# A change to a kernel

A Trainium2 kernel in raw Bass. Each change is traced through the code before it is run; then its result is given, and at the end why.

## The inputs

From the reference program:

~~~python
kernel_name = 'mk_xattn_ffn_d1_seqx_r8_5c8827'
~~~

The reference program's inputs, by name, type and shape:

~~~text
x: float32 [1, 1024, 128]
ctx_1024: float32 [1, 6404, 128]
L0_xattn_w_cq: float32 [128]
L0_xattn_b_cq: float32 []
L0_xattn_w_c: float32 [128]
L0_xattn_b_c: float32 []
L0_xattn_w_q: float32 [128]
L0_xattn_b_q: float32 []
L0_xattn_W_l: float32 [128, 512]
L0_xattn_b_l: float32 [128]
L0_ffn_wr: float32 [128, 8]
L0_ffn_br: float32 [8]
L0_ffn_w1: float32 [8, 128, 512]
L0_ffn_b1: float32 [8, 512]
L0_ffn_w2: float32 [8, 512, 128]
L0_ffn_b2: float32 [8, 128]
~~~

## The kernel

This version passes the check below. Parts that the changes do not touch are left out, as marked.

~~~python
import concourse.bass as bass
from concourse import mybir
from contextlib import ExitStack
import math
F32 = mybir.dt.float32
F16 = mybir.dt.float16
I32 = mybir.dt.int32
ACT = mybir.ActivationFunctionType
ALU = mybir.AluOpType
AX = mybir.AxisListType
P = 128
def build(nc, x, ctxT, w3, b3, wlT, b_l, wr, br, w1, b1, w2, b2, out):
    N, D = x.shape
    Q = ctxT.shape[1]
    E, _, F = w1.shape
    T = N // P
    QT = -(-Q // P)
    QP = QT * P
    FC = F // P
    CH = 512
    NCH = -(-Q // CH)
    GR = 2 * CH
    NG = -(-Q // GR)
    TW = GR // P
    TAILP = QP - (NG - 1) * GR
    QE = Q - (NG - 1) * GR
    GS = 16.0
    LIFT = 14 * math.log(2.0)
# ... lines 29 to 39 stand in the diff
    RING = 3
    FILLS = -(-NB // RING)
    BATCHES = ((0, 3), (3, 7), (7, 11), (11, NB))
    XRE = E * F + (F + D) + (F + D) // 2
    AHEAD = 5
    SLOTS = 8
    PARTS = 4
    BANKS = 3
# ... lines 48 to 53 left out
    with es:
        def sb(name, shape, dt=F32):
            return es.enter_context(nc.sbuf_tensor(name, shape, dt))
        def sem(name):
            return es.enter_context(nc.semaphore(name))
        tri = sb("tri", [P, E, E])
# ... lines 60 to 62 left out
        wp = sb("wp", [P, 4, E * F], F16)
# ... lines 64 to 67 left out
        S = sb("S", [P, SLOTS, GR])
# ... lines 69 to 78 left out
        ones = sb("ones", [P, P])
# ... lines 80 to 82 left out
        before = sb("before", [P, P], F16)
        ones16 = sb("ones16", [P, P], F16)
        stageT = sb("stageT", [P, Q])
# ... lines 86 to 103 left out
        eb = sb("eb", [P, T])
        es1 = sb("es1", [P, 1])
        warm = sb("warm", [P, 3])
        Bi = sb("Bi", [P, 1])
        q2c = sb("q2c", [P, 1])
# ... lines 109 to 122 stand in the diff
        qT_flat = qT[:, :, :, :].rearrange("p n a w -> p (n a w)")
        aT, caT = qT_flat[:, 0:2 * N].bitcast(F32), qT_flat[:, 2 * N:4 * N].bitcast(F32)
        pay = qT_flat[:, 4 * N:4 * N + 2 * T * ROW].bitcast(F32).rearrange("p (t w) -> p t w", w=ROW)
        at = [0]
        late = S[:, 3:SLOTS, :].rearrange("p s w -> p (s w)")
        def carve(n, dt=F32):
            at[0] += n
# ... lines 130 to 146 stand in the diff
        x2n = pay[:, :, 0:D]
# ... lines 148 to 158 stand in the diff
        psS = [es.enter_context(nc.psum_tensor(f"psS{i}", [P, GR], F32)) for i in range(BANKS)]
        psX = es.enter_context(nc.psum_tensor("psX", [P, CH], F32))
        psO = es.enter_context(nc.psum_tensor("psO", [P, CH], F32))
        psA = [psO, psX]
        x_landed = sem("x_landed")
# ... lines 164 to 211 left out
        x2n_ready = sem("x2n_ready")
# ... lines 213 to 216 left out
        chosen_ready = sem("chosen_ready")
        ranks_in_psum = sem("ranks_in_psum")
        dve_chain = sem("dve_chain")
        route_consts = sem("route_consts")
# ... lines 221 to 226 left out
        tokens_ready = sem("tokens_ready")
        experts_ready = sem("experts_ready")
        pos_ready = sem("pos_ready")
        rows_sent = sem("rows_sent")
        rows_landed = [sem(f"rows_landed{g}") for g in range(len(BATCHES))]
        rest_landed = [sem(f"rest_landed{g}") for g in range(len(BATCHES))]
        block_w_landed = [sem(f"block_w_landed{k}") for k in range(WSLOTS)]
        chosen_rows = sem("chosen_rows")
        xT_in_psum = sem("xT_in_psum")
        xT_high = sem("xT_high")
        xT_low = sem("xT_low")
        h_in_psum = sem("h_in_psum")
        h_high = sem("h_high")
        h_full = sem("h_full")
        h_low = sem("h_low")
        y_in_psum = sem("y_in_psum")
        y_part = sem("y_part")
        y_ready = sem("y_ready")
# ... lines 245 to 261 stand in the diff
        aT_psum = [psS[2][:, 0:CH], psS[2][:, CH:GR], psS[2][:, CH:GR], psO[:, 0:P]]
        z_psum = [psS[0][:, 0:CH], psS[1][:, 0:CH], psO[:, P:P + D]]
        x2T_psum = [psS[2][:, 0:CH], psS[2][:, CH:GR]]
# ... lines 265 to 270 stand in the diff
        def columns(n):
            w = cols(n, GR)[1] - n * GR
            buf = qT[:, n, :, :] if n < NG - 1 else qTend[:, :, :]
            return buf[:, 0, 0:w], buf[:, 1, 0:w]
        def rows_of(n):
            k = len(tiles(n))
# ... lines 277 to 296 left out
        def block_w(b):
            k = b % WSLOTS
            return spare[k // (WSLOTS // 2)][:, k % (WSLOTS // 2) * 4 * F:(k % (WSLOTS // 2) + 1) * 4 * F]\
                .rearrange("p (a f) -> p a f", f=F)
        @block.sync
        def _(sp):
            sp.dma_start(x_sb[:, :, :], x.rearrange("(t p) d -> p t d", p=P)).then_inc(x_landed, 16)
            for n in range(NG):
                a, b = cols(n, GR)
                sp.dma_start(stageT[:, a:b], ctxT[:, a:b]).then_inc(qT_landed[n], 16)
            sp.dma_start(blr[:, :], b_l.rearrange("(o d) -> o d", o=1).broadcast_to([P, D])).then_inc(late_landed, 16)
            sp.dma_start(brs[:, :], br.rearrange("(o d) -> o d", o=1).broadcast_to([P, E])).then_inc(late_landed, 16)
            sp.dma_start(wrs[:, :], wr).then_inc(late_landed, 16)
            sp.dma_start(wl[:, :, :], wlT.rearrange("(k p) o -> p k o", p=P)).then_inc(late_landed, 16)
            for n in (0, 2, 1, 3, 5, 4, 6):
                sp.wait_ge(qTh_ready, n + 1)
                if n in DVE_LOW:
                    sp.wait_ge(qTl_ready, DVE_LOW.index(n) + 1)
                else:
                    sp.wait_ge(qTl_pool_ready, POOL_LOW.index(n) + 1)
                src, dst = rows_of(n)
                sp.dma_start_transpose(dst, src).then_inc(qn_landed[n], 16)
            def transpose(t, e):
                wait_low(sp, t, e)
                if t > 0:
                    sp.wait_ge(pv_done, (t - 1) * NG + e + 1)
                src, _, _, dst = piece(t, e)
                sp.dma_start_transpose(dst, src).then_inc(pT_landed[e], 16)
# ... lines 325 to 328 left out
            def load_w2(k):
                n = E // H
                sp.dma_start(stageT[:, k * WC:(k + 1) * WC].rearrange("p (e k d) -> p e k d", k=FC, d=D),
                             w2[k * n:(k + 1) * n].rearrange("e (k p) d -> p e k d", p=P)).then_inc(w_landed[H + k], 16)
# ... lines 333 to 335 left out
            for r in (0, 32):
                sp.dma_start(b12f[r:r + E, 0:F], b1).then_inc(b12_landed, 16)
                sp.dma_start(b12f[r:r + E, F:F + D], b2).then_inc(b12_landed, 16)
            for e in range(1, NG):
                transpose(0, e)
            sp.dma_start(x_re, x.rearrange("(t p) d -> p t d", p=P)).then_inc(x_re_landed, 16)
# ... lines 342 to 350 left out
            sp.wait_ge(empty_ready, 2)
            for k in range(FILLS):
                k0, k1 = k * RING, min((k + 1) * RING, NB)
                sp.dma_start(xs[k0 * P:k1 * P, :].rearrange("(k p) w -> p k w", p=P),
                             empty[:, :].unsqueeze(1).broadcast_to([P, k1 - k0, ROW])).then_inc(slots_emptied, 16)
            expert_reg = [sp.alloc_register(f"expert{j}") for j in range(NB)]
            sp.wait_ge(w_low, T)
            sp.wait_ge(experts_ready, 1)
            sp.reg_load(expert_reg[0:FIRST], bexp[0:1, 0:FIRST])
# ... lines 360 to 366 stand in the diff
                sp.dma_start(rows[:, s0:s1, a:b],
# ... lines 368 to 397 stand in the diff
            nc.gpsimd.memset(ones[:, :], 1.0).then_inc(consts_ready, 1)
            pool.wait_ge(consts_ready, 2)
            nc.gpsimd.affine_select(out=idf[:, :], in_=idf[:, :], compare_op=ALU.not_equal, fill=1.0, base=0,
                                    pattern=[[-1, P]], channel_multiplier=1).then_inc(consts_ready, 1)
            nc.gpsimd.memset(qTend[:, :, :], 0.0).then_inc(consts_ready, 1)
            nc.gpsimd.memset(Ptail[:, :, :], 0.0).then_inc(consts_ready, 1)
            for n in POOL_LOW:
                pool.wait_ge(qTh_ready, n + 1)
                hi, lo = columns(n)
                for a in range(0, GR, CHUNK):
                    r = slice(a, a + CHUNK)
                    last = nc.gpsimd.tensor_tensor(lo[:, r], stageT[:, n * GR + a:n * GR + a + CHUNK], hi[:, r],
                                                   ALU.subtract)
# ... lines 411 to 414 left out
            def then(ins):
                step[0] += 1
                ins.then_inc(route_consts, 1)
                pool.wait_ge(route_consts, step[0])
            def numbers(dst, n, pattern, base=0):
# ... lines 420 to 426 stand in the diff
                                         pattern=[[1, E], [-1, E]], channel_multiplier=0))
            then(nc.gpsimd.memset(ones16[:, :], 1.0))
            then(nc.gpsimd.affine_select(out=before[:, :], in_=ones16[:, :], compare_op=ALU.is_gt, fill=0.0, base=0,
                                         pattern=[[1, P]], channel_multiplier=-1))
            then(nc.gpsimd.iota(token[:, :], pattern=[[P, T]], base=0, channel_multiplier=1))
            then(nc.gpsimd.tensor_copy(row_no[:, :], token[:, 0:1]))
            then(nc.gpsimd.tensor_scalar(row_no[32:64, :], row_no[32:64, :], -32.0, None, ALU.add))
            def low_piece(t, e):
                pool.wait_ge(high_done, t * NG + e + 1)
                _, hi, lo, _ = piece(t, e)
# ... lines 437 to 442 left out
            nc.gpsimd.tensor_scalar(g32[:, CH:N], cT[:, CH:N], vecs16[:, 0:1], vecs16[:, 1:2], ALU.mult,
                                    ALU.add).then_inc(late_g_ready, 1)
            pool.wait_ge(late_g_ready, 1)
            nc.gpsimd.tensor_copy(gh[:, CH:N], g32[:, CH:N]).then_inc(late_gh_ready, 1)
            pool.wait_ge(late_gh_ready, 1)
            nc.gpsimd.tensor_tensor(gl[:, CH:N], g32[:, CH:N], gh[:, CH:N], ALU.subtract).then_inc(late_gl_ready, 1)
            low_piece(0, 3)
            pool.wait_ge(b12_landed, 64)
            then(nc.gpsimd.memset(b12[:, :], 0.0))
            then(nc.gpsimd.tensor_copy(b12[0:E, :], b12f[0:E, :]))
            then(nc.gpsimd.tensor_copy(b12t[32:32 + E, :], b12f[32:32 + E, :]))
            nc.gpsimd.tensor_tensor(b12[32:32 + E, :], b12f[32:32 + E, :], b12t[32:32 + E, :],
                                    ALU.subtract).then_inc(b12_ready, 1)
            pool.wait_ge(b12_ready, 1)
            nc.gpsimd.memset(empty[:, :], 0.0).then_inc(empty_ready, 1)
# ... lines 458 to 467 stand in the diff
                pool.wait_ge(w_landed[n], 16)
                if n == H:
                    pool.wait_ge(w_low, H)
                for a in range(0, WC, CHUNK):
                    last = nc.gpsimd.tensor_copy(parts[:, 0, at + a:at + a + CHUNK], src[:, a:a + CHUNK])
                last.then_inc(w_high, 1)
                pool.wait_ge(w_high, n + 1)
                for a in range(0, WC, CHUNK):
                    last = nc.gpsimd.tensor_tensor(parts[:, 1, at + a:at + a + CHUNK], src[:, a:a + CHUNK],
                                                   parts[:, 0, at + a:at + a + CHUNK], ALU.subtract)
# ... lines 478 to 481 left out
            nc.gpsimd.tensor_tensor(x_re, x_re, blr[:, :].unsqueeze(1).broadcast_to([P, T, D]),
                                    ALU.add).then_inc(x_re_ready, 1)
# ... lines 484 to 486 left out
                low_piece(t, 3)
                for n in splits[t]:
                    split(n)
            for e in (1, 3, 5):
# ... lines 491 to 506 stand in the diff
                                        oob_is_err=False).then_inc(y_landed, 16)
            pool.wait_ge(y_landed, 16 * NB)
        @block.scalar
        def _(act):
# ... lines 511 to 516 left out
            nc.scalar.activation(warm[:, 0:1], ones[:, 0:1], ACT.Sqrt)
            deviation(1, 0, H)
            for n in range(NG):
# ... lines 520 to 523 left out
                nc.scalar.copy(columns(n)[0], stageT[:, a:b]).then_inc(qTh_ready, 1)
            act.wait_ge(cT_in_psum, 1)
            act.wait_ge(g_ready, 2)
            nc.scalar.copy(cT[:, 0:CH], cT_psum[0][:, :]).then_inc(cT_ready, 1)
# ... lines 528 to 533 left out
            nc.scalar.copy(cT[:, CH:N], cT_psum[1][:, :]).then_inc(cT_ready, 1)
# ... lines 535 to 539 left out
            def high(t, e):
# ... lines 541 to 548 left out
                _, hi, _, _ = piece(t, e)
                nc.scalar.copy(hi, slot(t, e)).then_inc(high_done, 1)
# ... lines 551 to 562 left out
            for t in range(H, TA):
                nc.scalar.activation(x2n[:, t, :], x1[:, t, :], ACT.Identity, bias=sc1[:, t:t + 1],
                                     scale=rstd[:, t:t + 1]).then_inc(x2n_act_ready, 1)
            for g, (a, b) in enumerate(((0, H), (H, TA))):
                act.wait_ge(x2T_in_psum, g + 1)
                nc.scalar.copy(x2T[:, a * P:b * P], x2T_psum[g][:, 0:(b - a) * P]).then_inc(x2T_ready, 1)
# ... lines 569 to 576 stand in the diff
                act.wait_ge(xT_in_psum, g + 1)
                nc.scalar.copy(xTp[:, 0, s0:s1, :], psXT[g % 2][:, 0:(s1 - s0) * P].rearrange("p (b w) -> p b w", w=P))\
                    .then_inc(xT_high, 1)
            def hidden(b):
                i = b % RING
                act.wait_ge(h_in_psum, b + 1)
                if b >= RING:
                    act.wait_ge(y_in_psum, b - RING + 1)
# ... lines 585 to 591 stand in the diff
                hidden(b)
        @block.vector
        def _(dve):
            chain = [0]
            def link(ins):
                chain[0] += 1
                ins.then_inc(dve_chain, 1)
                dve.wait_ge(dve_chain, chain[0])
# ... lines 600 to 607 left out
            def variance(t0, t1):
                r = slice(t0, t1)
                nc.vector.tensor_scalar(sc2[:, r], mv[:, r, 1], EPS, None, ALU.add).then_inc(var_ready, 1)
# ... lines 611 to 619 left out
            def normalise(src, dst, t0, t1, done):
                variance(t0, t1)
                deviation(t0, t1)
                for t in range(t0, t1):
                    nc.vector.tensor_scalar(dst[:, t, :], src[:, t, :], mv[:, t, 0:1], rstd[:, t:t + 1],
                                            ALU.subtract, ALU.mult).then_inc(done, 1)
# ... lines 626 to 629 left out
            nc.vector.tensor_scalar(vecs16[:, :], vecs[:, 0:2], GS, None, ALU.mult).then_inc(vecs16_ready, 1)
            dve.wait_ge(vecs16_ready, 1)
            nc.vector.tensor_copy(b3r[:, :], b3s[:, :].broadcast_to([3, T])).then_inc(g_ready, 1)
# ... lines 633 to 636 left out
            nc.vector.tensor_tensor(gl[:, 0:CH], g32[:, 0:CH], gh[:, 0:CH], ALU.subtract).then_inc(g_ready, 1)
            def low_qT(n):
# ... lines 639 to 641 left out
                nc.vector.tensor_tensor(lo, stageT[:, a:b], hi, ALU.subtract).then_inc(qTl_ready, 1)
            def scores(u, n):
                dve.wait_ge(scores_in_psum, u * NG + n + 1)
                past = u * (NG - 1) + n - SLOTS
                if past == -1:
                    dve.wait_ge(c_late_ready, T - H)
# ... lines 648 to 657 left out
            def row_max(u):
                dve.wait_ge(scores_out, (u + 1) * NG)
                nc.vector.tensor_reduce(out=mx[:, u:u + 1], in_=mxp[:, :], axis=AX.X, op=ALU.max).then_inc(max_parts, 1)
                dve.wait_ge(max_parts, u + 1)
                nc.vector.tensor_scalar(negb[:, u:u + 1], mx[:, u:u + 1], -1.0, LIFT,
                                        ALU.mult, ALU.add).then_inc(negb_ready, 1)
            def low(t, e):
# ... lines 665 to 667 left out
                _, hi, lo, _ = piece(t, e)
                nc.vector.tensor_tensor(lo, slot(t, e), hi, ALU.subtract).then_inc(low_done, 1)
            def attended(t):
                acc = psA[t % 2]
                nc.vector.tensor_reduce(out=Ls[:, :], in_=Lp[:, t * NG:(t + 1) * NG], axis=AX.X,
                                        op=ALU.add).then_inc(o_small, 1)
# ... lines 674 to 677 left out
                nc.vector.tensor_scalar(otmp[:, :], acc[:, 0:D], Li[:, :], None, ALU.mult).then_inc(o_small, 1)
                dve.wait_ge(o_small, 3 * t + 3)
                nc.vector.scalar_tensor_tensor(out=a_sb[:, t * D:(t + 1) * D], in0=acc[:, D:2 * D],
                                               scalar=Li[:, :], in1=otmp[:, :], op0=ALU.mult,
                                               op1=ALU.add).then_inc(o_out, 1)
# ... lines 683 to 690 left out
            nc.vector.scalar_tensor_tensor(out=sc1[:, H:T], in0=mv[:, H:T, 0], scalar=-1.0, in1=rstd[:, H:T],
                                           op0=ALU.mult, op1=ALU.mult).then_inc(shift_ready, 1)
# ... lines 693 to 698 left out
            for u in range(1, T):
# ... lines 700 to 708 left out
                if u == 1:
                    dve.wait_ge(row_term_in_psum, 1)
                    nc.vector.tensor_copy(row_term[:, :], psX[:, 0:T]).then_inc(row_term_ready, 1)
            low(T - 2, NG - 1)
            def transposed(g):
# ... lines 714 to 718 left out
                nc.vector.tensor_tensor(caT[:, a:b], aT[:, a:b], cT[:, a:b], ALU.mult).then_inc(caT_ready, 1)
# ... lines 720 to 730 left out
            nc.vector.tensor_reduce(out=m1[:, :], in_=Mrow[:, :], axis=AX.X, op=ALU.max).then_inc(m1_ready, 1)
# ... lines 732 to 734 left out
            nc.vector.tensor_reduce(out=m2[:, :], in_=psS[1][0:1, 0:P], axis=AX.X, op=ALU.max).then_inc(m2_ready, 1)
            transposed(0)
            dve.wait_ge(top_in_psum, 1)
            nc.vector.tensor_scalar(nM[:, :], psS[0][:, CH:CH + 1], -1.0, None, ALU.mult).then_inc(nM_ready, 1)
# ... lines 739 to 745 left out
            nc.vector.scalar_tensor_tensor(out=wc2[:, :], in0=wl[:, 3, :], scalar=q2c[:, :], in1=wl[:, 0, :],
                                           op0=ALU.mult, op1=ALU.add).then_inc(wc2_ready, 1)
# ... lines 748 to 756 left out
            nc.vector.scalar_tensor_tensor(out=sc1[:, H:TA], in0=mv[:, H:TA, 0], scalar=-1.0, in1=rstd[:, H:TA],
                                           op0=ALU.mult, op1=ALU.mult).then_inc(shift_ready, 1)
            for t in range(H):
                nc.vector.tensor_scalar(x2n[:, t, :], x1[:, t, :], mv[:, t, 0:1], rstd[:, t:t + 1],
                                        ALU.subtract, ALU.mult).then_inc(x2n_ready, 1)
            attended(T - 1)
            transposed(3)
            iob = iota_e[:, :].unsqueeze(1)
            def best(logits, t0, t1):
                n, r = t1 - t0, slice(t0, t1)
                io = iob.broadcast_to([P, n, E])
                logit = logits.rearrange("p (t e) -> p t e", e=E)
                link(nc.vector.tensor_reduce(out=rmx[:, r], in_=logit, axis=AX.X, op=ALU.max))
                link(nc.vector.tensor_tensor(cand[:, r, :], logit,
                                             rmx[:, r].unsqueeze(2).broadcast_to([P, n, E]), ALU.is_lt))
                link(nc.vector.scalar_tensor_tensor(out=cand[:, r, :], in0=cand[:, r, :], scalar=float(E), in1=io,
                                                    op0=ALU.mult, op1=ALU.add))
                link(nc.vector.tensor_reduce(out=rmx[:, r], in_=cand[:, r, :], axis=AX.X, op=ALU.min))
                return io, rmx[:, r].unsqueeze(2).broadcast_to([P, n, E])
# ... lines 776 to 786 stand in the diff
                                         nblk[:, :].unsqueeze(1).broadcast_to([P, E, E]), ALU.mult))
# ... lines 788 to 808 stand in the diff
                nc.vector.tensor_tensor(xTp[:, 1, s0:s1, :],
                                        psXT[g % 2][:, 0:(s1 - s0) * P].rearrange("p (b w) -> p b w", w=P),
                                        xTp[:, 0, s0:s1, :], ALU.subtract).then_inc(xT_low, 1)
            def hidden_low(b):
                i = b % RING
                dve.wait_ge(h_full, b + 1)
                nc.vector.tensor_tensor(hp[:, i, 1, :], hf[:, i, :], hp[:, i, 0, :], ALU.subtract).then_inc(h_low, 1)
# ... lines 816 to 841 stand in the diff
                if b >= 1:
                    finish_half(b - 1)
# ... lines 844 to 855 stand in the diff
            def turn_c(h):
                for t in range(h * H, (h + 1) * H):
                    if h == 0:
                        pe.wait_ge(c_ready, t + 1)
                    else:
                        pe.wait_ge(c_late_ready, t - H + 1)
                    last = nc.tensor.transpose(cT_psum[h][:, (t - h * H) * P:(t - h * H + 1) * P], c_sb[:, t, :],
# ... lines 863 to 865 left out
            def scores(u, c):
# ... lines 867 to 870 left out
                dst = bank(u, n)[:, (c % 2) * CH:(c % 2) * CH + b - a]
# ... lines 872 to 904 left out
            for c in range(NCH):
                if c % 2 == 0 and c // 2 in DVE_LOW:
                    pe.wait_ge(qTl_ready, DVE_LOW.index(c // 2) + 1)
                elif c % 2 == 0:
                    pe.wait_ge(qTl_pool_ready, POOL_LOW.index(c // 2) + 1)
# ... lines 910 to 933 left out
            def linear_a(g):
# ... lines 935 to 939 left out
                for t in range(t0, t1):
                    k = t // H if t < T - 1 else 2
                    dst = z_psum[k][:, (t - GROUPS[k][0]) * D:(t - GROUPS[k][0] + 1) * D]
                    r = slice(t * P, (t + 1) * P)
                    nc.tensor.matmul(dst, aT[:, r], wl[:, 1, :], start=(t == GROUPS[k][0]), stop=False,
                                     skip_group_check=True)
# ... lines 946 to 953 left out
            def turn_x2():
                for g, (t0, t1) in enumerate(((0, H), (H, TA))):
                    if g == 0:
                        pe.wait_ge(x2n_ready, H)
                    else:
                        pe.wait_ge(x2n_act_ready, TA - H)
# ... lines 960 to 963 left out
            def router():
                pe.wait_ge(late_landed, 16 * NLATE)
                nc.tensor.matmul(router_psum.rearrange("p (t e) -> p t e", e=E), ones[0:1, :],
                                 brs[0:1, :].unsqueeze(1).broadcast_to([1, TA, E]), start=True, stop=False,
                                 skip_group_check=True)
# ... lines 969 to 985 left out
            nc.tensor.transpose(psS[1][0:1, 0:P], m1[:, :], idf[:, :]).then_inc(m1T_in_psum, 1)
# ... lines 987 to 1004 left out
                weighted(T - 1, e)
            turn_x2()
            turn_a(3)
            router()
# ... lines 1009 to 1015 stand in the diff
                                 oneh[:, t, :].unsqueeze(1).broadcast_to([P, TA - 1 - t, E]),
                                 start=False, stop=(t == TA - 2), skip_group_check=True)
# ... lines 1018 to 1061 stand in the diff
            def down(b):
                i = b % RING
                if b >= RING:
                    pe.wait_ge(y_ready, b - RING + 1)
                pe.wait_ge(h_high, b + 1)
                for f in range(FC):
                    nc.tensor.matmul(psY[i].rearrange("p (a d) -> p a d", a=2), hp[:, i, 0, f * P:(f + 1) * P],
                                     weights(b)[:, 2:4, f * P:(f + 1) * P],
                                     start=(f == 0), stop=False, skip_group_check=True)
                nc.tensor.matmul(psY[i][:, 0:D], bias_rows(b), b12[:, F:F + D], start=False, stop=False, skip_group_check=True)
                pe.wait_ge(h_low, b + 1)
                for f in range(FC):
                    last = nc.tensor.matmul(psY[i][:, 0:D], hp[:, i, 1, f * P:(f + 1) * P],
                                            weights(b)[:, 2, f * P:(f + 1) * P],
                                            start=False, stop=(f == FC - 1), skip_group_check=True)
                last.then_inc(y_in_psum, 1)
# ... lines 1078 to 1096 stand in the diff
    import concourse.bacc as _bacc
    from concourse import mybir as _mybir
    from concourse.bass_utils import run_bass_kernel_spmd as _run
    a = {k: _np.asarray(v) for k, v in inputs.items()}
    arrays = {
        "in_x": a["x"][0],
        "in_ctxT": a["ctx_1024"][0].T,
        "in_w3": _np.stack([a["L0_xattn_w_cq"], a["L0_xattn_w_q"], a["L0_xattn_w_c"]], axis=1),
# ... lines 1105 to 1122 left out
~~~

## The check

Each version is built for the chip and then run in the instruction-level simulator with its race detector on. The run must end, and the outputs must be finite and agree with the reference within bounds. A version can fail by a data race, a semaphore race, a deadlock, NaN or inf, wrong values, a read of memory that it has not written, or a refusal by the build. The simulator fills memory that was never written with NaN and refuses most reads of bytes that still belong to an earlier tile.

## Change 1, to the kernel above

~~~diff
--- before.py
+++ after.py
@@ -29,11 +29,10 @@
     EPS = 1e-5
     WC = E * F // (T // 2)
     TA = T - 1
-    NB = TA + E - 1
-    NBLK = E + NB
-    ROUTE_CONSTS = 19
+    NB = T + E - 1
+    ROUTE_CONSTS = 16
     WSLOTS = 12
-    FIRST = 2
+    FIRST = 4
     NSMALL, NLATE = 2, 4
     ROW = 2 * D + 1
     NOWHERE = 1 << 20
@@ -109,14 +108,13 @@
         wrs = sb("wrs", [P, E])
         brs = sb("brs", [P, E])
         iota_e = sb("iota_e", [P, E])
-        kedge = sb("kedge", [P, E, TA])
+        kedge = sb("kedge", [P, E, T])
         slot_no = sb("slot_no", [P, NB, E])
         row_no = sb("row_no", [P, 1])
         token = sb("token", [P, T], I32)
         wc2 = gh[:, 0:2 * D].bitcast(F32)
         x_re = stageT[:, XRE:XRE + N].rearrange("p (t d) -> p t d", d=D)
         b12 = stageT[:, XRE + N:XRE + N + (F + D) // 2].bitcast(F16)
-        pick = stageT[:, E * F:E * F + E * P // 2].bitcast(F16).rearrange("p (e w) -> p e w", w=P)
         empty = stageT[:, E * F + E * P // 2:E * F + E * P // 2 + ROW]
         ints = stageT[:, XRE - NB * E:XRE].bitcast(I32)
         w1raw = w2p[:, :, :].rearrange("p a n -> p (a n)").bitcast(F32)
@@ -130,17 +128,19 @@
             got = late[:, at[0] - n:at[0]]
             return got.bitcast(dt) if dt != F32 else got
         rows = carve(NB * ROW).rearrange("p (b w) -> p b w", w=ROW)
-        more = carve(E * TA).rearrange("p (a b) -> p a b", b=TA)
+        more = carve(E * T).rearrange("p (a b) -> p a b", b=T)
         below = carve(E * E).rearrange("p (a b) -> p a b", b=E)
         rank = carve(TA * E).rearrange("p (a b) -> p a b", b=E)
         cand = carve(T * E).rearrange("p (a b) -> p a b", b=E)
-        mask = carve(E)
-        chosen = carve(NB // 2, F16)
+        chosen = carve((NB + 1) // 2, F16)
         past = carve(NB * E).rearrange("p (a b) -> p a b", b=E)
-        oneh = carve(TA * E // 2, F16).rearrange("p (a b) -> p a b", b=E)
+        hit = carve(NB * E).rearrange("p (a b) -> p a b", b=E)
+        oneh = carve(T * E // 2, F16).rearrange("p (a b) -> p a b", b=E)
         nblk, sblk, eblk = carve(E), carve(E), carve(E)
-        posf, rmx, bexpf = carve(TA), carve(T), carve(NB)
-        pos, bexp = carve(TA, I32), carve(NB, I32)
+        nall, extra, ahead, shift = carve(E), carve(E), carve(E), carve(E)
+        place, over, opened, worth = carve(E), carve(E), carve(E), carve(E)
+        posf, rmx, bexpf, fix = carve(T), carve(T), carve(NB), carve(NB)
+        pos, bexp, bexp_all = carve(T, I32), carve(NB, I32), carve(NB, I32)
         parts_ring = Phl[:, :, :, :].rearrange("p r a w -> p (r a w)")
         spare = [PT[:, :, :].rearrange("p j c -> p (j c)"), qn[:, :, :].rearrange("p j d -> p (j d)")]
         hp = parts_ring[:, 0:RING * 2 * F].rearrange("p (r a f) -> p r a f", r=RING, a=2)
@@ -148,11 +148,10 @@
         x1 = pay[:, :, D:2 * D]
         x2T = S[:, 0, :]
         hf = parts_ring[:, RING * 2 * F:RING * 4 * F].bitcast(F32).rearrange("p (r f) -> p r f", f=F)
-        xTp = S[:, 1:3, :].rearrange("p r w -> p (r w)")[:, 0:(NB + 1) * P].bitcast(F16)\
+        xTp = S[:, 1:3, :].rearrange("p r w -> p (r w)")[:, 0:NB * P].bitcast(F16)\
             .rearrange("p (a b w) -> p a b w", a=2, w=P)
         yf = stageT[:, 0:NB * D].rearrange("p (b d) -> p b d", d=D)
         yt = stageT[:, NB * D:(NB + RING) * D].rearrange("p (r d) -> p r d", d=D)
-        y7 = stageT[:, (NB + RING) * D:(NB + RING + E) * D].rearrange("p (e d) -> p e d", d=D)
         x_sb = S[:, SLOTS - 1, :].rearrange("p (t d) -> p t d", d=D)
         b12f = stageT[0:40, E * F:E * F + F + D]
         b12t = stageT[0:40, E * F + F + D:E * F + F + D + (F + D) // 2].bitcast(F16)
@@ -245,17 +244,16 @@
         y_landed = sem("y_landed")
         x7T_in_psum = sem("x7T_in_psum")
         x7T_ready = sem("x7T_ready")
-        x7T_high = sem("x7T_high")
-        x7T_low = sem("x7T_low")
         router7_in_psum = sem("router7_in_psum")
-        mask_ready = sem("mask_ready")
-        out7_landed = sem("out7_landed")
+        chosen7_ready = sem("chosen7_ready")
+        ranks7_in_psum = sem("ranks7_in_psum")
+        pos7_ready = sem("pos7_ready")
         xs = nc.dram_tensor("rows_by_expert", [NB * P, ROW], F32).ap()
         block = es.enter_context(nc.Block())
         psH = [psS[i][:, 0:CH] for i in range(RING)]
         psY = [psS[i][:, CH:CH + 2 * D] for i in range(RING)]
         psXT = [psX, psO]
-        X_TURN = [E - 1, E + 1] + [E + s0 - 3 for s0, _ in BATCHES[2:]]
+        X_TURN = [0, 1] + [s0 - 3 for s0, _ in BATCHES[2:]]
         H = T // 2
         GROUPS = ((0, H), (H, T - 1), (T - 1, T))
         TURNS = ((0, H), (H, T - 2), (T - 2, T - 1), (T - 1, T))
@@ -265,6 +263,7 @@
         cT_psum = [psO, psX]
         router_psum = psS[0][:, CH:CH + TA * E]
         rank_psum, count_psum = psS[0][:, 0:TA * E], psS[1][:, 0:E]
+        rank7_psum, count7_psum = psX[:, 2 * E:3 * E], psX[:, 4 * E:5 * E]
         x7T_psum, router7_psum = psO[:, 2 * P:3 * P], psX[:, 0:E]
         POOL_LOW = (0, 2, 3, 5)
         DVE_LOW = [n for n in range(NG) if n not in POOL_LOW]
@@ -360,7 +359,7 @@
             ex = [sp.snap(r, min_val=0, max_val=E - 1) for r in expert_reg[0:FIRST]]
             def fetch(b):
                 if b >= WSLOTS:
-                    sp.wait_ge(y_in_psum, E + b - WSLOTS + 1)
+                    sp.wait_ge(y_in_psum, b - WSLOTS + 1)
                 sp.dma_start(block_w(b), wp[:, :, bass.ds(ex[b] * F, F)]).then_inc(block_w_landed[b % WSLOTS], 16)
             def block_rows(g, a, b, done):
                 s0, s1 = BATCHES[g]
@@ -368,30 +367,27 @@
                              xs[s0 * P:s1 * P, a:b].rearrange("(b p) w -> p b w", p=P)).then_inc(done[g], 16)
             for b in range(FIRST):
                 fetch(b)
-            sp.reg_load(expert_reg[FIRST:NB], bexp[0:1, FIRST:NB])
+            sp.wait_ge(experts_ready, 2)
+            sp.reg_load(expert_reg[FIRST:NB], bexp_all[0:1, FIRST:NB])
             ex += [sp.snap(r, min_val=0, max_val=E - 1) for r in expert_reg[FIRST:NB]]
-            sp.wait_ge(rows_sent, 16 * TA)
+            sp.wait_ge(rows_sent, 16 * T)
             block_rows(0, 0, D, rows_landed)
             block_rows(1, 0, D, rows_landed)
-            fetch(2)
+            fetch(4)
             block_rows(0, D, ROW, rest_landed)
-            fetch(3)
+            fetch(5)
             block_rows(1, D, ROW, rest_landed)
-            fetch(4)
-            fetch(5)
+            fetch(6)
             block_rows(2, 0, D, rows_landed)
-            fetch(6)
+            fetch(7)
             block_rows(2, D, ROW, rest_landed)
-            fetch(7)
             fetch(8)
+            fetch(9)
             block_rows(3, 0, D, rows_landed)
-            fetch(9)
+            fetch(10)
             block_rows(3, D, ROW, rest_landed)
-            for b in range(10, NB):
+            for b in range(11, NB):
                 fetch(b)
-            sp.wait_ge(y_ready, E)
-            sp.dma_start(out[TA * P:N, :], y7[:, E - 1, :]).then_inc(out7_landed, 16)
-            sp.wait_ge(out7_landed, 16)
         @block.gpsimd
         def _(pool):
             nc.gpsimd.memset(idf[:, :], 0.0).then_inc(consts_ready, 1)
@@ -420,7 +416,7 @@
                 then(nc.gpsimd.iota(ints[:, 0:n], pattern=pattern, base=base, channel_multiplier=0))
                 then(nc.gpsimd.tensor_copy(dst, ints[:, 0:n]))
             numbers(iota_e[:, :], E, [[1, E]])
-            numbers(kedge[:, :, :].rearrange("p e k -> p (e k)"), E * TA, [[0, E], [P, TA]])
+            numbers(kedge[:, :, :].rearrange("p e k -> p (e k)"), E * T, [[0, E], [P, T]])
             numbers(slot_no[:, :, :].rearrange("p b e -> p (b e)"), NB * E, [[P, NB], [0, E]])
             then(nc.gpsimd.memset(tri[:, :, :], float(P)))
             then(nc.gpsimd.affine_select(out=tri[:, :, :], in_=tri[:, :, :], compare_op=ALU.is_gt, fill=0.0, base=0,
@@ -458,10 +454,6 @@
             pool.wait_ge(empty_ready, 1)
             nc.gpsimd.iota(empty[:, 2 * D:ROW].bitcast(I32), pattern=[[0, 1]], base=NOWHERE,
                            channel_multiplier=0).then_inc(empty_ready, 1)
-            then(nc.gpsimd.memset(pick[:, :, :], 0.0))
-            for r in (0, 32):
-                then(nc.gpsimd.affine_select(out=pick[:, :, :], in_=pick[:, :, :], compare_op=ALU.not_equal, fill=1.0,
-                                             base=-r, pattern=[[-1, E], [0, P]], channel_multiplier=1))
             def split(n):
                 parts, raw, at = (w1p, w1raw, n * WC) if n < H else (w2p, stageT, (n - H) * WC)
                 src = raw[:, at:at + WC]
@@ -491,16 +483,19 @@
                 low_piece(T - 1, e)
             pool.wait_ge(x2n_ready, H)
             pool.wait_ge(x2n_act_ready, TA - H)
-            nc.gpsimd.tensor_copy(pay[:, 0:TA, 2 * D:ROW].bitcast(I32),
-                                  token[:, 0:TA].unsqueeze(2)).then_inc(tokens_ready, 1)
+            nc.gpsimd.tensor_copy(pay[:, :, 2 * D:ROW].bitcast(I32),
+                                  token[:, :].unsqueeze(2)).then_inc(tokens_ready, 1)
             pool.wait_ge(tokens_ready, 1)
             pool.wait_ge(slots_emptied, 16 * FILLS)
             pool.wait_ge(pos_ready, 1)
-            for t in range(TA):
+            for t in range(T):
+                if t == TA:
+                    pool.wait_ge(x2n_ready, H + 1)
+                    pool.wait_ge(pos7_ready, 1)
                 pool.indirect_dma_start(out=xs, out_offset=bass.IndirectOffsetOnAxis(ap=pos[:, t:t + 1], axis=0),
                                         in_=pay[:, t, :], in_offset=None).then_inc(rows_sent, 16)
             for b in range(NB):
-                pool.wait_ge(y_ready, E + b + 1)
+                pool.wait_ge(y_ready, b + 1)
                 pool.indirect_dma_start(out=out, out_offset=bass.IndirectOffsetOnAxis(
                                             ap=rows[:, b, 2 * D:ROW].bitcast(I32), axis=0),
                                         in_=yf[:, b, :], in_offset=None, bounds_check=N - 1,
@@ -569,8 +564,6 @@
             deviation(4, TA, T)
             nc.scalar.activation(warm[:, 2:3], es1[:, :], ACT.Gelu)
             act.wait_ge(x7T_in_psum, 1)
-            nc.scalar.copy(xTp[:, 0, NB, :], x7T_psum).then_inc(x7T_high, 1)
-            act.wait_ge(x7T_low, 1)
             nc.scalar.copy(x2T[:, TA * P:N], x7T_psum).then_inc(x7T_ready, 1)
             def x_high(g):
                 s0, s1 = BATCHES[g]
@@ -585,7 +578,7 @@
                     act.wait_ge(h_low, b - RING + 1)
                 nc.scalar.activation(hp[:, i, 0, :], psH[i], ACT.Gelu).then_inc(h_high, 1)
                 nc.scalar.activation(hf[:, i, :], psH[i], ACT.Gelu).then_inc(h_full, 1)
-            for b in range(NBLK):
+            for b in range(NB):
                 for g, (s0, _) in enumerate(BATCHES):
                     if b == X_TURN[g]:
                         x_high(g)
@@ -776,11 +769,11 @@
             dve.wait_ge(route_consts, ROUTE_CONSTS)
             dve.wait_ge(router_in_psum, 1)
             io, first = best(router_psum, 0, TA)
-            nc.vector.tensor_tensor(oneh[:, :, :], io, first, ALU.is_equal).then_inc(chosen_ready, 1)
+            nc.vector.tensor_tensor(oneh[:, 0:TA, :], io, first, ALU.is_equal).then_inc(chosen_ready, 1)
             residual(2)
             statistics(x1, TA, T)
             dve.wait_ge(ranks_in_psum, 1)
-            link(nc.vector.tensor_tensor(more[:, :, :], count_psum.unsqueeze(2).broadcast_to([P, E, TA]),
+            link(nc.vector.tensor_tensor(more[:, :, :], count_psum.unsqueeze(2).broadcast_to([P, E, T]),
                                          kedge[:, :, :], ALU.is_gt))
             link(nc.vector.tensor_reduce(out=nblk[:, :], in_=more[:, :, :], axis=AX.X, op=ALU.add))
             link(nc.vector.tensor_tensor(below[:, :, :], tri[:, :, :],
@@ -788,21 +781,49 @@
             link(nc.vector.tensor_reduce(out=sblk[:, :], in_=below[:, :, :], axis=AX.X, op=ALU.add))
             link(nc.vector.tensor_tensor(rank[:, :, :], rank_psum.rearrange("p (t e) -> p t e", e=E),
                                          sblk[:, :].unsqueeze(1).broadcast_to([P, TA, E]), ALU.add))
-            link(nc.vector.tensor_tensor(rank[:, :, :], rank[:, :, :], oneh[:, :, :], ALU.mult))
-            link(nc.vector.tensor_reduce(out=posf[:, :], in_=rank[:, :, :], axis=AX.X, op=ALU.add))
-            nc.vector.tensor_copy(pos[:, :], posf[:, :]).then_inc(pos_ready, 1)
+            link(nc.vector.tensor_tensor(rank[:, :, :], rank[:, :, :], oneh[:, 0:TA, :], ALU.mult))
+            link(nc.vector.tensor_reduce(out=posf[:, 0:TA], in_=rank[:, :, :], axis=AX.X, op=ALU.add))
+            nc.vector.tensor_copy(pos[:, 0:TA], posf[:, 0:TA]).then_inc(pos_ready, 1)
             normalise(x1, x2n, TA, T, x2n_ready)
             link(nc.vector.scalar_tensor_tensor(out=eblk[:, :], in0=nblk[:, :], scalar=float(P), in1=sblk[:, :],
                                                 op0=ALU.mult, op1=ALU.add))
             link(nc.vector.tensor_tensor(past[:, :, :], eblk[:, :].unsqueeze(1).broadcast_to([P, NB, E]),
                                          slot_no[:, :, :], ALU.is_le))
-            dve.wait_ge(x7T_high, 1)
-            nc.vector.tensor_tensor(xTp[:, 1, NB, :], x7T_psum, xTp[:, 0, NB, :], ALU.subtract).then_inc(x7T_low, 1)
             link(nc.vector.tensor_reduce(out=bexpf[:, :], in_=past[:, :, :], axis=AX.X, op=ALU.add))
             nc.vector.tensor_scalar(bexp[:, :], bexpf[:, :], float(E - 1), None, ALU.min).then_inc(experts_ready, 1)
-            dve.wait_ge(route_consts, ROUTE_CONSTS)
-            link(nc.vector.tensor_scalar(bexpf[:, :], bexpf[:, :], float(E - 1), None, ALU.min))
-            nc.vector.tensor_scalar(chosen[:, :], bexpf[:, :], row_no[:, :], None, ALU.is_equal).then_inc(chosen_rows, 1)
+            dve.wait_ge(router7_in_psum, 1)
+            io, first = best(router7_psum, TA, T)
+            nc.vector.tensor_tensor(oneh[:, TA:T, :], io, first, ALU.is_equal).then_inc(chosen7_ready, 1)
+            dve.wait_ge(ranks7_in_psum, 1)
+            link(nc.vector.tensor_tensor(more[:, :, :], count7_psum.unsqueeze(2).broadcast_to([P, E, T]),
+                                         kedge[:, :, :], ALU.is_gt))
+            link(nc.vector.tensor_reduce(out=nall[:, :], in_=more[:, :, :], axis=AX.X, op=ALU.add))
+            link(nc.vector.tensor_tensor(extra[:, :], nall[:, :], nblk[:, :], ALU.subtract))
+            link(nc.vector.tensor_tensor(below[:, :, :], tri[:, :, :],
+                                         extra[:, :].unsqueeze(1).broadcast_to([P, E, E]), ALU.mult))
+            link(nc.vector.tensor_reduce(out=ahead[:, :], in_=below[:, :, :], axis=AX.X, op=ALU.add))
+            link(nc.vector.scalar_tensor_tensor(out=shift[:, :], in0=ahead[:, :], scalar=eblk[:, E - 1:E],
+                                                in1=eblk[:, :], op0=ALU.add, op1=ALU.subtract))
+            link(nc.vector.tensor_tensor(place[:, :], rank7_psum, sblk[:, :], ALU.add))
+            link(nc.vector.tensor_tensor(over[:, :], place[:, :], eblk[:, :], ALU.is_ge))
+            link(nc.vector.tensor_tensor(over[:, :], over[:, :], shift[:, :], ALU.mult))
+            link(nc.vector.tensor_tensor(place[:, :], place[:, :], over[:, :], ALU.add))
+            link(nc.vector.tensor_tensor(place[:, :], place[:, :], oneh[:, TA, :], ALU.mult))
+            link(nc.vector.tensor_reduce(out=posf[:, TA:T], in_=place[:, :], axis=AX.X, op=ALU.add))
+            nc.vector.tensor_copy(pos[:, TA:T], posf[:, TA:T]).then_inc(pos7_ready, 1)
+            link(nc.vector.tensor_scalar(opened[:, :], ahead[:, :], eblk[:, E - 1:E], None, ALU.add))
+            link(nc.vector.scalar_tensor_tensor(out=worth[:, :], in0=iota_e[:, :], scalar=-float(E), in1=extra[:, :],
+                                                op0=ALU.add, op1=ALU.mult))
+            link(nc.vector.tensor_tensor(hit[:, :, :], opened[:, :].unsqueeze(1).broadcast_to([P, NB, E]),
+                                         slot_no[:, :, :], ALU.is_equal))
+            link(nc.vector.tensor_tensor(hit[:, :, :], hit[:, :, :],
+                                         worth[:, :].unsqueeze(1).broadcast_to([P, NB, E]), ALU.mult))
+            link(nc.vector.tensor_reduce(out=fix[:, :], in_=hit[:, :, :], axis=AX.X, op=ALU.add))
+            link(nc.vector.tensor_tensor(fix[:, :], fix[:, :], bexpf[:, :], ALU.add))
+            nc.vector.tensor_scalar(bexp_all[:, :], fix[:, :], float(E - 1), None, ALU.min).then_inc(experts_ready, 1)
+            link(nc.vector.tensor_scalar(fix[:, :], fix[:, :], float(E - 1), None, ALU.min))
+            nc.vector.tensor_scalar(chosen[:, 0:NB], fix[:, :], row_no[:, :], None, ALU.is_equal)\
+                .then_inc(chosen_rows, 1)
             def x_low(g):
                 s0, s1 = BATCHES[g]
                 dve.wait_ge(xT_high, g + 1)
@@ -816,26 +837,14 @@
             def finish_half(b):
                 dve.wait_ge(y_in_psum, b + 1)
                 half, t = psY[b % RING][:, D:2 * D], yt[:, b % RING, :]
-                if b >= E:
-                    g = [s0 <= b - E < s1 for s0, s1 in BATCHES].index(True)
-                    dve.wait_ge(rest_landed[g], 16)
-                    nc.vector.tensor_tensor(t, half, rows[:, b - E, D:2 * D], ALU.add).then_inc(y_part, 1)
-                    return
-                dve.wait_ge(mask_ready, 1)
-                dve.wait_ge(y_ready, b)
-                nc.vector.scalar_tensor_tensor(out=t, in0=half, scalar=mask[:, b:b + 1],
-                                               in1=x1[:, TA, :] if b == 0 else y7[:, b - 1, :],
-                                               op0=ALU.mult, op1=ALU.add).then_inc(y_part, 1)
+                dve.wait_ge(rest_landed[[s0 <= b < s1 for s0, s1 in BATCHES].index(True)], 16)
+                nc.vector.tensor_tensor(t, half, rows[:, b, D:2 * D], ALU.add).then_inc(y_part, 1)
             def finish(b):
                 dve.wait_ge(y_in_psum, b + 1)
                 dve.wait_ge(y_part, b + 1)
                 half, t = psY[b % RING][:, 0:D], yt[:, b % RING, :]
-                if b >= E:
-                    nc.vector.tensor_tensor(yf[:, b - E, :], half, t, ALU.add).then_inc(y_ready, 1)
-                    return
-                nc.vector.scalar_tensor_tensor(out=y7[:, b, :], in0=half, scalar=mask[:, b:b + 1], in1=t,
-                                               op0=ALU.mult, op1=ALU.add).then_inc(y_ready, 1)
-            for b in range(NBLK):
+                nc.vector.tensor_tensor(yf[:, b, :], half, t, ALU.add).then_inc(y_ready, 1)
+            for b in range(NB):
                 for g, (s0, _) in enumerate(BATCHES):
                     if b == X_TURN[g]:
                         x_low(g)
@@ -844,12 +853,8 @@
                 hidden_low(b)
                 if b >= 1:
                     finish(b - 1)
-                if b == 0:
-                    dve.wait_ge(router7_in_psum, 1)
-                    io, first = best(router7_psum, TA, T)
-                    nc.vector.tensor_tensor(mask[:, :].unsqueeze(1), io, first, ALU.is_equal).then_inc(mask_ready, 1)
-            finish_half(NBLK - 1)
-            finish(NBLK - 1)
+            finish_half(NB - 1)
+            finish(NB - 1)
         @block.tensor
         def _(pe):
             pe.wait_ge(consts_ready, 3)
@@ -1009,7 +1014,7 @@
             linear_a(3)
             linear_c(2)
             pe.wait_ge(chosen_ready, 1)
-            nc.tensor.matmul(rank_psum, before[:, :], oneh[:, :, :].rearrange("p t e -> p (t e)"),
+            nc.tensor.matmul(rank_psum, before[:, :], oneh[:, 0:TA, :].rearrange("p t e -> p (t e)"),
                              start=True, stop=False, skip_group_check=True)
             for t in range(TA - 1):
                 nc.tensor.matmul(rank_psum[:, (t + 1) * E:TA * E], ones16[:, :],
@@ -1018,44 +1023,58 @@
             for t in range(TA):
                 last = nc.tensor.matmul(count_psum, ones16[:, :], oneh[:, t, :], start=(t == 0), stop=(t == TA - 1))
             last.then_inc(ranks_in_psum, 1)
+            for t in range(TA):
+                nc.tensor.matmul(rank7_psum, ones16[:, :], oneh[:, t, :], start=(t == 0), stop=False,
+                                 skip_group_check=True)
+            for t in range(TA):
+                nc.tensor.matmul(count7_psum, ones16[:, :], oneh[:, t, :], start=(t == 0), stop=False,
+                                 skip_group_check=True)
+            nc.tensor.matmul(router7_psum, ones[0:1, :], brs[0:1, :], start=True, stop=False, skip_group_check=True)
+            filler = ones[:, :].bitcast(F16)
+            def fill(n):
+                for _ in range(n):
+                    nc.tensor.matmul(psS[2][:, 0:CH], filler[:, 0:P],
+                                     filler.unsqueeze(1).broadcast_to([P, 2, 2 * P]), start=True, stop=True)
+            fill(8)
             pe.wait_ge(x2n_ready, H + 1)
             nc.tensor.transpose(x7T_psum, x2n[:, TA, :], idf[:, :]).then_inc(x7T_in_psum, 1)
-            def router_last():
-                pe.wait_ge(x7T_ready, 1)
-                nc.tensor.matmul(router7_psum, ones[0:1, :], brs[0:1, :], start=True, stop=False)
-                nc.tensor.matmul(router7_psum, x2T[:, TA * P:N], wrs[:, :], start=False, stop=True)\
-                    .then_inc(router7_in_psum, 1)
+            pe.wait_ge(x7T_ready, 1)
+            nc.tensor.matmul(router7_psum, x2T[:, TA * P:N], wrs[:, :], start=False, stop=True,
+                             skip_group_check=True).then_inc(router7_in_psum, 1)
+            pe.wait_ge(chosen7_ready, 1)
+            nc.tensor.matmul(rank7_psum, before[:, :], oneh[:, TA, :], start=False, stop=True, skip_group_check=True)
+            nc.tensor.matmul(count7_psum, ones16[:, :], oneh[:, TA, :], start=False, stop=True,
+                             skip_group_check=True).then_inc(ranks7_in_psum, 1)
+            fill(14)
+            pe.wait_ge(rows_sent, 16 * TA)
+            fill(6)
+            pe.wait_ge(rows_sent, 16 * T)
+            fill(8)
             def turn(g):
                 s0, s1 = BATCHES[g]
                 pe.wait_ge(rows_landed[g], 16)
-                if g == 0:
-                    pe.wait_ge(mask_ready, 1)
                 if g >= 2:
                     pe.wait_ge(xT_low, g - 1)
                 for b in range(s0, s1):
                     last = nc.tensor.transpose(psXT[g % 2][:, (b - s0) * P:(b - s0 + 1) * P], rows[:, b, 0:D], idf[:, :])
                 last.then_inc(xT_in_psum, 1)
             def weights(b):
-                return wp[:, :, b * F:(b + 1) * F] if b < E else block_w(b - E)
+                return block_w(b)
             def bias_rows(b):
-                return pick[:, b, :] if b < E else chosen[:, b - E:b - E + 1].broadcast_to([P, P])
+                return chosen[:, b:b + 1].broadcast_to([P, P])
             def up(b):
-                i, j = b % RING, b - E if b >= E else NB
-                if b >= E:
-                    g = [s0 <= j < s1 for s0, s1 in BATCHES].index(True)
-                    pe.wait_ge(xT_low, g + 1)
-                    pe.wait_ge(block_w_landed[j % WSLOTS], 16 * (j // WSLOTS + 1))
-                    pe.wait_ge(chosen_rows, 1)
-                else:
-                    pe.wait_ge(x7T_low, 1)
+                i = b % RING
+                pe.wait_ge(xT_low, [s0 <= b < s1 for s0, s1 in BATCHES].index(True) + 1)
+                pe.wait_ge(block_w_landed[b % WSLOTS], 16 * (b // WSLOTS + 1))
+                pe.wait_ge(chosen_rows, 1)
                 if b >= RING:
                     pe.wait_ge(h_full, b - RING + 1)
                 for f in range(FC):
                     dst = psH[i][:, f * P:(f + 1) * P]
                     w_h, w_l = (weights(b)[:, a, f * P:(f + 1) * P] for a in range(2))
-                    nc.tensor.matmul(dst, w_h, xTp[:, 0, j, :], start=True, stop=False)
-                    nc.tensor.matmul(dst, w_h, xTp[:, 1, j, :], start=False, stop=False)
-                    nc.tensor.matmul(dst, w_l, xTp[:, 0, j, :], start=False, stop=False)
+                    nc.tensor.matmul(dst, w_h, xTp[:, 0, b, :], start=True, stop=False)
+                    nc.tensor.matmul(dst, w_h, xTp[:, 1, b, :], start=False, stop=False)
+                    nc.tensor.matmul(dst, w_l, xTp[:, 0, b, :], start=False, stop=False)
                     last = nc.tensor.matmul(dst, b12[:, f * P:(f + 1) * P],
                                             bias_rows(b), start=False, stop=True)
                 last.then_inc(h_in_psum, 1)
@@ -1078,19 +1097,16 @@
             pe.wait_ge(b12_ready, 1)
             pe.wait_ge(route_consts, ROUTE_CONSTS)
             pe.wait_ge(w_low, T)
+            turn(0)
             up(0)
-            router_last()
+            turn(1)
             up(1)
-            for b in range(NBLK):
-                if b == E - 2:
-                    turn(0)
+            for b in range(NB):
                 for g, (s0, _) in enumerate(BATCHES):
-                    if g >= 2 and b == E + s0 - 5:
+                    if g >= 2 and b == s0 - 5:
                         turn(g)
-                if b + 2 < NBLK:
+                if b + 2 < NB:
                     up(b + 2)
-                if b == E - 2:
-                    turn(1)
                 down(b)
 def kernel(**inputs):
     import numpy as _np
~~~

### Trace

1. The hunks in order.
   - Constants: `NB = T + E - 1`, `ROUTE_CONSTS = 16`, `FIRST = 4`.
   - Buffers: `kedge` widened to T, `pick` and `y7` dropped, the `late` carve grown (`hit`, `place`, `bexp_all` and others), `xTp` now `NB*P`.
   - Semaphores: `x7T_high`, `x7T_low`, `mask_ready` and `out7_landed` go; `chosen7_ready`, `ranks7_in_psum` and `pos7_ready` come; `X_TURN` is shifted.
   - PSUM: `rank7_psum = psX[:, 2E:3E]` and `count7_psum = psX[:, 4E:5E]`, beside `router7_psum = psX[:, 0:E]`.
   - SP: `fetch` renumbered, a wait on `experts_ready` 2, a wait on `rows_sent` `16*T`, the `out7` store removed.
   - Pool: `pick` constants removed, T scatters instead of TA, `y_ready` counts without E.
   - ACT: the high copy of x7T removed, the loop runs to NB.
   - DVE: a second routing for tile 7, the `mask` path removed.
   - PE: rank7, count7 and router7 matmuls, `fill`, the dense blocks removed, turns renumbered.

2. Sizes. `b12f` has 40 partitions for rows 0 and 32, so E is at most 8; with T = 8 and E = 8, TA = 7 and NB goes from 14 to 15. The last batch is (11, 15), four blocks, 4*128 = 512 columns, one bank of psX or psO. `FILLS` is 5 both times. `xTp` takes 15*128 = 1920 of the 2048 fp32 in `S[:, 1:3]`. It fits.

3. `ROUTE_CONSTS`. The removed code held one `then(memset)` and two `then(affine_select)`: 19 - 3 = 16. The constant agrees.

4. Waits on SP. `fetch(b)` for b = 12 waits `y_in_psum` 1, b = 14 waits 3; `down` supplies one per block. `block_w_landed[b % 12]` is met at 16 on the first round and 32 for b = 12 to 14. `experts_ready` receives two increments from DVE, and `bexp_all` is written before the second. Fetch coverage is 0 to 3, 4 to 10, then 11 to 14: all 15. This closes.

5. Could the turns deadlock? PE does `turn(0)`, `up(0)`, `turn(1)`, `up(1)`. ACT's `X_TURN` is [0, 1, 4, 8], so `x_high(0)` precedes `hidden(0)` and `x_high(1)` precedes `hidden(1)`. `turn(2)` falls at b = 2, after `up(3)`, needs `xT_low` 1, and `up(7)` comes at b = 5. ACT runs `x_high(2)` at block 4, whose predecessors need `h_in_psum` 4; `up(3)` ran at b = 1. No cycle shows.

6. The tile-7 chain. DVE normalises x7, PE waits `x2n_ready` H+1 and transposes into psO, ACT copies and raises `x7T_ready`, and PE finishes `router7_psum`. DVE reads it, writes `oneh[:, TA:T]`, raises `chosen7_ready`; PE adds and raises `ranks7_in_psum`; DVE raises `pos7_ready`; Pool sends the eighth scatter. All links are present, and DVE does not wait on anything behind itself.

7. Do PE writes meet DVE reads in psX? PE's rank7 work begins after `chosen_ready`, which follows `attended(T - 1)` on DVE. While DVE reads the logits, PE stands at `pe.wait_ge(chosen7_ready, 1)`. `turn(0)` rewrites psX only after `rows_landed[0]`, which lies behind `rows_sent` `16*T`, `pos7_ready` and DVE's read of `rank7_psum`. Ordered.

8. `fill`. `ones` read as fp16 gives 0 and 1.875, both finite. It writes `psS[2][:, 0:CH]`, whose last printed reader is ACT's copy of `x2T_psum`; the router's use of x2T precedes, though its exact wait is left out. The output is `[P, 512]` against a moving `[P, 2, 256]`: the element counts agree. The printed lines show that the builder accepts a differing rank: the passing kernel's `rank_psum` matmul has a 2-D output against a 3-D moving operand.

9. Accumulation in psX. Three groups are open at once in one bank and the same four quadrants. In order:
   - rank7: t = 0 with `start=True`, t = 1 to 6 with `start=False`; columns 16 to 23 hold the counts of tiles 0 to 6.
   - count7: t = 0 again with `start=(t == 0)`.
   - router7: `start=True` with the bias.
   - later, router7 `start=False`; then rank7 `before` x `oneh[TA]` with `start=False`, and count7 with `start=False`.

   Question: do the bits of columns 16 to 23 and 32 to 39 survive until the last two matmuls? The Trainium skill's PSUM page states that a `first_mm` matmul clears the written-bits of the whole 2 KiB bank over the quadrants written, and that a later matmul without it then overwrites where the bit is clear. psX is `[P, CH]` fp32, exactly one bank. All three outputs cover 128 partitions.

10. By hand. After the rank7 group the bits at 16 to 23 are set. count7's first matmul clears them and sets 32 to 39. The router7 bias matmul clears 32 to 39 and sets 0 to 7. The closing router7 matmul adds correctly. The closing rank7 matmul finds clear bits and overwrites: only the rank inside tile 7 remains. The closing count7 matmul likewise leaves only tile 7's counts. `skip_group_check=True` silences the group check here.

11. Does the kernel itself rely on the bank-wide clear? `linear_a` starts only with `start=(t == GROUPS[k][0])` and lets the other tiles' columns overwrite in that bank. A clear limited to the written columns would not fit that use, so the rule of step 9 is the one in force.

12. Consequence. `place = rank7_psum + sblk` starts each expert's tile-7 tokens at rank 0 of its region, on positions already given to tokens of tiles 0 to 6. `nall` is at most 1, so `extra` is 0 or negative instead of the blocks added. `over` stays 0 for experts with a block. The scatter into `xs` lands on occupied rows; one token of each pair is lost, and its output row is never computed. The values in the arithmetic stay finite.

13. Ranking. The cleared bits are certain on every schedule, since PE runs its matmuls in order. The forecast is wrong values, about a hundred rows of the output. Output rows left unwritten could show as NaN if the output buffer starts so, and colliding scatters could be reported as a race; both are less certain forms of the same fault.

Verdict before the run: it gives wrong values (chance of passing: 9 in 100).

### Result

The version failed with a data race.

~~~text
RaceCondition: Single-core race (core 0)
WRITE(rows_by_expert) without proper synchronization with prior op WRITE(rows_by_expert) that updates rows_sent to 16, but this WRITE only waited on rows_sent >= 0. Both are SDMA packets (numbered per (queue, engine) ring, over the whole run, in the order their producers registered them): prior is packet #0 on SWDGE queue 0 (qPoolDynamic) engine 5; current is packet #7 on SWDGE queue 0 (qPoolDynamic) engine 0: different SDMA engines of one queue, and nothing but a waited semaphore orders packets across engines. Remedy: wait the earlier DMA's semaphore before issuing the later one, or keep ever [cut]
Prior Instruction I-636 :  PL DMACopy out=[dt.float32@rows_by_expert_set:[[257, 1920], [1, 257]]] in=[dt.float32@qT_set+2048:[[6144, 128], [1, 257]], dt.int32@S_set+7589:[[8192, 128], [1, 1]], R[Pool_last_index_634]] queue=qPoolDynamic mode=Copy oob_is_err=True cce_op=AluOpType.bypass single_packet=False ant_dge_precooked=False  update:S[rows_sent]+=16
Current Instruction I-659 :  PL DMACopy out=[dt.float32@rows_by_expert_set:[[257, 1920], [1, 257]]] in=[dt.float32@qT_set+3847:[[6144, 128], [1, 257]], dt.int32@S_set+7596:[[8192, 128], [1, 1]], R[Pool_last_index_657]] queue=qPoolDynamic mode=Copy oob_is_err=True cce_op=AluOpType.bypass single_packet=False ant_dge_precooked=False  update:S[rows_sent]+=16
~~~

## Trying a fix

Steps 10 and 12 found it. I-636 and I-659 read index columns `S_set+7589` and `S_set+7596`, `pos[:, 0]` and `pos[:, 7]`: tile 7's scatter hits tile 0's rows. One `start=True` must open psX. Likewise `rows_sent` at `16 * TA` is unsafe: the eighth scatter's increments are unordered.

~~~diff
--- before.py
+++ after.py
@@ -249,4 +249,5 @@
         ranks7_in_psum = sem("ranks7_in_psum")
         pos7_ready = sem("pos7_ready")
+        rows7_sent = sem("rows7_sent")
         xs = nc.dram_tensor("rows_by_expert", [NB * P, ROW], F32).ap()
         block = es.enter_context(nc.Block())
@@ -371,5 +372,6 @@
             sp.reg_load(expert_reg[FIRST:NB], bexp_all[0:1, FIRST:NB])
             ex += [sp.snap(r, min_val=0, max_val=E - 1) for r in expert_reg[FIRST:NB]]
-            sp.wait_ge(rows_sent, 16 * T)
+            sp.wait_ge(rows_sent, 16 * TA)
+            sp.wait_ge(rows7_sent, 16)
             block_rows(0, 0, D, rows_landed)
             block_rows(1, 0, D, rows_landed)
@@ -494,5 +496,6 @@
                     pool.wait_ge(pos7_ready, 1)
                 pool.indirect_dma_start(out=xs, out_offset=bass.IndirectOffsetOnAxis(ap=pos[:, t:t + 1], axis=0),
-                                        in_=pay[:, t, :], in_offset=None).then_inc(rows_sent, 16)
+                                        in_=pay[:, t, :], in_offset=None)\
+                    .then_inc(rows_sent if t < TA else rows7_sent, 16)
             for b in range(NB):
                 pool.wait_ge(y_ready, b + 1)
@@ -1028,7 +1031,7 @@
                                  skip_group_check=True)
             for t in range(TA):
-                nc.tensor.matmul(count7_psum, ones16[:, :], oneh[:, t, :], start=(t == 0), stop=False,
+                nc.tensor.matmul(count7_psum, ones16[:, :], oneh[:, t, :], start=False, stop=False,
                                  skip_group_check=True)
-            nc.tensor.matmul(router7_psum, ones[0:1, :], brs[0:1, :], start=True, stop=False, skip_group_check=True)
+            nc.tensor.matmul(router7_psum, ones[0:1, :], brs[0:1, :], start=False, stop=False, skip_group_check=True)
             filler = ones[:, :].bitcast(F16)
             def fill(n):
@@ -1049,5 +1052,5 @@
             pe.wait_ge(rows_sent, 16 * TA)
             fill(6)
-            pe.wait_ge(rows_sent, 16 * T)
+            pe.wait_ge(rows7_sent, 16)
             fill(8)
             def turn(g):
~~~

The rank7 matmul at t = 0 clears the bank's bits; count7 and router7 then overwrite clear columns, and the closing matmuls add, so the eight scatters get distinct rows. Each wait on `rows_sent` or `rows7_sent` now counts every increment its semaphore receives. One semaphore is added where the change had removed one net. The remaining risk is a fault in the later blocks, which the failing run may not have reached. Chance of passing: 82 in 100.

The patched version passed the check.

The run confirms the patch as a whole: the scatters no longer collide and the outputs agree; it was not run on a chip. The patch cures the fault and gives up no part of the change. The `rows7_sent` hunk was not tested alone, so it is unproven as a second fault. "One `start=True` must open psX" holds only while the three groups share that bank: a group moved to another bank could keep its own start.

## Why change 1 failed

The deciding rule is that of step 9, from the Trainium skill's PSUM page: a start clears the written-bits of the whole bank over the quadrants it writes, and a later matmul without one overwrites where the bit is still clear. Before the change psX held only the `router7_psum` group at this point, while `rank_psum` and `count_psum` lay in different banks, `psS[0]` and `psS[1]`, so no start fell inside another open group. The seven scatters took their positions from sums that nothing had cleared.

The second point is a rule about waits. An increment that a wait did not count, but that may help to meet its value, is safe only when it is ordered after the wait or after the increments that the wait counted. Pool sends the eighth scatter after `x2n_ready` and `pos7_ready`, which order it after neither the wait for `16 * TA` on PE nor the first seven scatters' increments.

The eighth scatter of the patched version still does not wait on the first seven. It is safe because its rows are distinct.

On a chip. The bit clearing is measured on trn2, and the skill's DMA page says that nothing orders DMAs across engines. One of the two rows is lost in any order.

The trace in hindsight. Steps 9, 10 and 12 reached the cause. Step 13 misranked its symptom: "colliding scatters could be reported as a race; both are less certain forms". Step 12 had already put two writes on one row. The Pool loop waits only `x2n_ready` and `pos7_ready` before t = TA, never `rows_sent`, so the unordered pair was as certain as the lost row, and it is met when the scatters run, before any output is compared.

Step 12's "`extra` is 0 or negative" is also too narrow: an expert with `nblk` 0 and a token in tile 7 gets 1. Step 13's "about a hundred rows" was not counted from anything printed.

No step examined `pe.wait_ge(rows_sent, 16 * TA)` with eight scatters adding to that semaphore: the eighth's increments may help to meet 112. No run showed this as a fault; the patched version removes it through `rows7_sent`. The message confirms step 2's sizes: 1920 = 15 × 128 rows, T = 8, so E = 8.

To carry over. When a second accumulation group opens in a PSUM bank and quadrant where another is unfinished, follow the bits past each start. If the sums become scatter positions, check whether the repeated rows are written by DMAs that no waited semaphore orders, since that race is met before wrong values.
